# A change to a kernel

A Trainium2 kernel in raw Bass. Each change is traced through the code before it is run; then its result is given, and at the end why.

## The inputs

From the reference program:

~~~python
kernel_name = 'mk_seq_postln_d2_jaxref_r8_359c28'
~~~

The reference program's inputs, by name, type and shape:

~~~text
L0_attn_x: float32 [4, 512, 256]
L0_attn_Wq: float32 [256, 256]
L0_attn_Wk: float32 [256, 256]
L0_attn_Wv: float32 [256, 256]
L0_attn_Wp: float32 [256, 256]
L0_attn_bp: float32 [256]
L0_ffn_router_w: float32 [256, 8]
L0_ffn_router_b: float32 [8]
L0_ffn_expert_w: float32 [8, 256, 256]
L0_ffn_expert_b: float32 [8, 256]
L0_ffn_out_w: float32 [256, 256]
L0_ffn_out_b: float32 [256]
L1_attn_w_q: float32 [256, 2048]
L1_attn_w_kv: float32 [256, 1024]
L1_attn_w_dense: float32 [2048, 256]
L1_ffn_router_w: float32 [8, 256]
L1_ffn_w1: float32 [1024, 256]
L1_ffn_b1: float32 [1024]
L1_ffn_w2: float32 [256, 1024]
L1_ffn_b2: float32 [256]
~~~

## The kernel

This version passes the check below. Parts that the changes do not touch are left out, as marked.

~~~python
from contextlib import ExitStack
import concourse.bass as bass
from concourse import mybir
F32 = mybir.dt.float32
BF16 = mybir.dt.bfloat16
ALU = mybir.AluOpType
ACT = mybir.ActivationFunctionType
AX = mybir.AxisListType
P = 128
E = 256
KE = E // P
NB = 4
TOK = 512
TT = TOK // P
NT = NB * TT
HEADS = 16
D0 = E // HEADS
D1 = 128
NH = NB * HEADS
VC = D0 + 1
NX = 8
# ... lines 22 to 25 left out
CH = 1024
NCH = 19
# ... lines 28 to 31 left out
S_OFF = {1: 0, 0: 256, 2: 384, 3: 768}
S_COLS = 1280
# ... lines 34 to 50 left out
DVE_X = 5
# ... lines 52 to 81 left out
POOL_HALVES = {slot - 3: half for slot, half in enumerate(
    (n, part) for n in range(NCH) for part in range(2) if part == 1 or n % 2 == 0)}
SPLIT_AT = {n: slot for slot, (n, part) in POOL_HALVES.items() if part == 1}
ACT_HIGH = {SPLIT_AT[n] - 1: n for n in range(1, NCH, 2)}
# ... lines 86 to 98 stand in the diff
    steps = []
    for n in range(NF + AHEAD):
# ... lines 101 to 103 left out
            steps.append(("outputs", n - AHEAD))
    return steps
# ... lines 106 to 112 stand in the diff
    with ctx:
        def sb(name, shape, dt=F32):
# ... lines 115 to 117 left out
        def ds(start, size):
            return slice(start, start + size)
# ... lines 120 to 122 left out
        w_hi = sb("w_hi", [P, NCH * CH + HEADS * NX], BF16)
        w_lo = sb("w_lo", [P, NCH * CH + HEADS * NX], BF16)
        wqkv_hi = sb("wqkv_hi", [P, KE, 3 * E], BF16)
        wqkv_lo = sb("wqkv_lo", [P, KE, 3 * E], BF16)
        scr = sb("scr", [P, 16384])
        att = sb("att", [P, 4 * S_COLS])
# ... lines 129 to 133 left out
        ones_b = sb("ones_b", [P, P], BF16)
# ... lines 135 to 140 left out
        rw_f = sb("rw_f", [P, 2, KE * NX])
        rw_hi = sb("rw_hi", [P, 2, KE * NX], BF16)
        rw_lo = sb("rw_lo", [P, 2, KE * NX], BF16)
# ... lines 144 to 163 left out
        def dense_rows(w):
            return w[:, WD:WD + HEADS * DW].rearrange("p (h c) -> p h c", c=DW)
        def chunk_at(w, n):
            if n in DENSE_CHUNKS:
                first = 4 * (n - DENSE_CHUNKS[0])
                return dense_rows(w)[:, first:first + 4, 0:E]
            return w[:, ds(n * CH + (HEADS * NX if n > DENSE_CHUNKS[-1] else 0), CH)]
        def staged(n):
            part = stage[:, ds((n % 2) * CH, CH)]
            return part.rearrange("p (h c) -> p h c", c=E) if n in DENSE_CHUNKS else part
# ... lines 174 to 180 stand in the diff
        v1_hi, v1_lo = w_hi[:, 2048:3072], w_lo[:, 2048:3072]
        ps_hi = [w_hi[:, 3072:3072 + S_COLS], wqkv_hi[:, :, :].rearrange("p k n -> p (k n)")[:, 0:S_COLS]]
        ps_lo = [w_lo[:, 3072:3072 + S_COLS], wqkv_lo[:, :, :].rearrange("p k n -> p (k n)")[:, 0:S_COLS]]
# ... lines 184 to 200 left out
        future, ident_s, future_s = [scr[:, 7968 + 64 * i:8032 + 64 * i].bitcast(BF16) for i in range(3)]
        mask_b, mask_s = past[:, 0, :], past[:, 1, :]
        v_tok = scr[:, 7168:7424]
        v_pos = [scr[:, 7424 + 272 * i:7696 + 272 * i].rearrange("p (u k d) -> p u k d", u=4, d=VC) for i in range(2)]
        probs = [att[:, 2 * S_COLS * i:2 * S_COLS * (i + 1)] for i in range(2)]
# ... lines 206 to 211 stand in the diff
        def tiles(base, n, width, dt=F32):
            return [scr[:, base + width * i:base + width * (i + 1)].bitcast(dt) if dt != F32
                    else scr[:, base + width * i:base + width * (i + 1)] for i in range(n)]
        rcc = scr[:, 7168:7168 + NH * TT].rearrange("p (u q) -> p u q", q=TT)
# ... lines 216 to 233 left out
        after = s_sb[1][:, 384:1280]
# ... lines 235 to 244 left out
        bank = [ctx.enter_context(nc.psum_tensor(f"bank{i}", [P, 512], F32)) for i in range(8)]
# ... lines 246 to 254 left out
        ch_done = sem("ch_done")
        eb_ready = sem("eb_ready")
# ... lines 257 to 288 left out
        ld_fold = sem("ld_fold")
# ... lines 290 to 298 left out
        def _(sp):
# ... lines 300 to 307 left out
            sp.dma_start(consts[:, P:CONSTS], const_d[:, P:CONSTS]).then_inc(ld_c, 16)
            sp.dma_start(xt_f[:, 1, :], x_t_d[:, 1, :]).then_inc(ld_x[1], 16)
            sp.wait_ge(w_lo_d, KE)
            for cc in range(2):
                sp.dma_start(stage[:, cc * CH:cc * CH + CH], wall_d[:, cc * CH:cc * CH + CH]).then_inc(ld_ch[cc], 16)
            sp.wait_ge(c_ready, C_ALL)
# ... lines 314 to 323 left out
            def load_small(i):
                if i == 0:
                    sp.dma_start(bp_bc[:, :], bp_d.partition_broadcast(P)).then_inc(ld_bp, 16)
                else:
                    sp.dma_start(*small[i - 1]).then_inc(ld_b, 16)
            def load_x(b):
                sp.wait_ge(x_lo_d, x_pieces(b - 1))
                sp.dma_start(xt_f[:, b % 2, :], x_t_d[:, b, :]).then_inc(ld_x[b % 2], 16)
            def load_chunk(cc):
                sp.wait_ge(ch_done, cc - 1)
                sp.dma_start(stage[:, (cc % 2) * CH:(cc % 2) * CH + CH],
                             wall_d[:, cc * CH:cc * CH + CH]).then_inc(ld_ch[cc % 2], 16)
            def v_out(g):
                sp.wait_ge(a["vt"], g + 1)
                sp.dma_start(v_dram[g * P:(g + 1) * P, :], v_tok).then_inc(v_wr, 16)
            def v_back(g):
                hold(sp, a["pv"], 3 * (g - 1))
                sp.wait_ge(v_wr, 16 * (g + 1))
# ... lines 342 to 345 left out
            for p in SLOTS:
# ... lines 347 to 360 left out
                if p == EB_SLOT:
                    sp.wait_ge(eb_ready, 1)
                    sp.wait_ge(a["vp"], NT)
                    for q in range(4):
# ... lines 365 to 370 stand in the diff
                    sp.wait_ge(*ready)
                    sp.dma_start_transpose(dst[u % 2][:, :].rearrange("p (b q) -> p b q", q=P), src[u % 2]
# ... lines 373 to 383 stand in the diff
                sp.dma_start_transpose(
                    chosen_t[:, b * TT * TOK:(b + 1) * TT * TOK].rearrange("p (b q) -> p b q", q=P),
                    chosen[:, b * TT * TOK:(b + 1) * TT * TOK]).then_inc(turned_picks[b], 16)
            for t, n in DEVIATIONS:
                if t < ALONE:
                    sp.wait_ge(e["x"], t + n)
                else:
                    sp.wait_ge(e["xl"], t - ALONE + 1)
                sp.dma_start(out_d[:, t:t + n, :],
                             x_tok[:, t * E:(t + n) * E].rearrange("p (t e) -> p t e", e=E)).then_inc(out_done, 16)
            sp.wait_ge(out_done, 16 * len(DEVIATIONS))
        @block.tensor
        def _(pe):
            def mm3(out, l_hi, l_lo, r_hi, r_lo, start, stop, check=False):
# ... lines 398 to 403 stand in the diff
            def l0_project(g):
                pe.wait_ge(x_lo_d, 1 if g == 0 else x_pieces(g // TT + 1))
                hold(pe, a["plo"], 2 * g)
                hold(pe, a["vc"], g - 3)
                for k, (hi, lo) in enumerate(tokens(g)):
# ... lines 409 to 422 left out
            def l0_stack(g, which):
# ... lines 424 to 440 left out
                last.then_inc(a[("tq", "tk")[which]], 1)
            def l0_scores(p, chunk):
# ... lines 443 to 448 left out
                for i, (qt, col) in enumerate(S_CHUNKS[chunk]):
# ... lines 450 to 459 left out
                    for h in range(2):
                        last = pe.matmul(out[h][:, col:col + w], q_stack[g % 2][half(h), ds(j * TOK + qt * P, P)],
                                         k_stack[g % 3][half(h), ds(j * TOK, w)], start=False, stop=True,
                                         skip_group_check=True)
                        if i == len(S_CHUNKS[chunk]) - 1:
                            last.then_inc(a["s"], 1)
            def l0_row_maxima(p):
# ... lines 467 to 471 left out
                pe.matmul(bank[2][:, :], ident_b[:, :], q_stack[g % 2][:, ds(j * TOK, TOK)], start=True, stop=False,
                          skip_group_check=True)
# ... lines 474 to 477 left out
            def l0_turned_scores(p, chunk):
# ... lines 479 to 482 left out
                for i, (kt, col) in enumerate(K_CHUNKS[chunk]):
# ... lines 484 to 492 left out
                    for h in range(2):
                        last = pe.matmul(out[h][:, col:col + w], k_stack[g % 3][half(h), ds(j * TOK + kt * P, P)],
                                         q_max[p % 2][half(h), kt * P:TOK], start=False, stop=True,
                                         skip_group_check=True)
                        if i == len(K_CHUNKS[chunk]) - 1:
                            last.then_inc(a["st"], 1)
            def l0_context(g, chunk):
# ... lines 500 to 510 left out
                last.then_inc(a["pv"], 1)
            def l0_context_turns(g):
                pe.wait_ge(a["pve"], g + 1)
                for qt in range(TT):
                    last = pe.transpose(bank[6][:, qt * P:(qt + 1) * P], ctx_t[:, qt * P:(qt + 1) * P], ident_f)
                last.then_inc(a["ct"], 1)
# ... lines 517 to 522 stand in the diff
                        l0_turned_scores(p, chunk)
                    if chunk == 0 and j == 0 and 0 <= g - 1 < NT:
                        l0_context(g - 1, 2)
# ... lines 526 to 537 left out
                    for what, t in early(p, chunk):
# ... lines 539 to 545 left out
                        elif what == "first":
                            if t == 0:
                                pe.wait_ge(ch_done, 1)
# ... lines 549 to 573 left out
            def first_project(t):
                pe.wait_ge(m["tlo"], TURNS.index(("cc", t)) + 1)
# ... lines 576 to 584 stand in the diff
                pe.wait_ge(m["r1"], min(TT * (b + 1) + 1, NT))
                for t in range(TT):
                    hi, lo = tb_hi[(TT * b + t) % TB], tb_lo[(TT * b + t) % TB]
                    for k in range(KE):
                        ks = slice(k * NX, (k + 1) * NX)
# ... lines 590 to 593 left out
            def experts(t, p):
# ... lines 595 to 601 left out
                if p == 0:
                    hold(pe, m["ge"], 4 * t)
                    for q in (1, 2, 3, 0):
                        rows = slice(32 * q, 32 * q + 3)
# ... lines 606 to 614 left out
            pe.wait_ge(ch_done, NCH)
            pe.wait_ge(eb_moved, 12 * 16)
            pe.wait_ge(a["vc"], NT)
            def l1_project(which, g, j=0):
# ... lines 619 to 633 left out
                else:
                    for k in range(KE):
                        base = WKV + k * 1024 + (g % 4) * P if which == "k" else WQ + k * 2048 + (g % 4) * TOK + j * P
                        last = mm3(out[:, :], w_hi[:, ds(base, P)], w_lo[:, ds(base, P)],
                                   xt_hi[:, k, ds(tok, TOK)], xt_lo[:, k, ds(tok, TOK)],
                                   k == 0, k == KE - 1)
# ... lines 640 to 645 stand in the diff
                    pe.wait_ge(m["ge"], 4 * NT)
                    l1_project("k", 0)
# ... lines 648 to 693 left out
            def turned_span(pt, kt, q0, n):
                first = S_OFF[q0] // P + kt
                blocks = pt[:, :].rearrange("p (b q) -> p b q", q=P)
                return blocks[:, first:first + 3 * (n - 1) + 1:3, :]
            def l1_pv(g, j):
# ... lines 699 to 704 left out
                for kt, q0, n in L1_SPANS:
                    vs = ds(vb + kt * P, P)
                    out = bank[6][:, q0 * P:(q0 + n) * P].rearrange("p (b q) -> p b q", q=P)
                    hi, lo = turned_span(pt_hi[j % 2], kt, q0, n), turned_span(pt_lo[j % 2], kt, q0, n)
                    pe.matmul(out, v1_hi[:, vs], hi, start=(kt, q0) == (0, 0), stop=False, skip_group_check=True)
# ... lines 710 to 732 stand in the diff
                    cs = ds(cb + hd * TOK, P)
                    ws = slice(WD + hd * DW, WD + (hd + 1) * DW)
                    last = mm3(out, ct_hi[:, cs], ct_lo[:, cs], w_hi[:, ws], w_lo[:, ws], hd == 0, hd == HEADS - 1, True)
                    if hd == 0:
                        for k in range(KE):
                            xs, ks = ds((g - TT) * P, P), slice(k * NX, (k + 1) * NX)
                            mm3(out[:, E:DW], xt_hi[:, k, xs], xt_lo[:, k, xs], router_hi[:, ks], router_lo[:, ks],
                                False, False, True)
                return last
# ... lines 742 to 748 stand in the diff
                if part == 1:
                    last.then_inc(c["o"], 1)
            def last_dense(t, h0, h1):
                if t == DONE + 1 and h0 == 0:
                    pe.wait_ge(c["od"], t)
                    pe.wait_ge(e["lgc"], DONE)
                pe.wait_ge(c["clo"], HEADS * (NB - 1) + h1)
# ... lines 756 to 758 left out
            def add_rows(t):
                pe.matmul(bank[DENSE_BANKS[t % TT]][:, 0:E], ident_f, x_tok[:, t * E:(t + 1) * E], start=False, stop=True,
                          skip_group_check=True).then_inc(e["sum"], 1)
            def l1_group(g, dense):
                for j in range(4):
# ... lines 764 to 771 left out
                    if is_last(g) and j >= 2:
                        if j == 2:
                            pe.wait_ge(c["plo"], NH)
                        last_dense(DONE, 6 * (j - 2), 6 * (j - 1))
                    if behind >= 2:
# ... lines 777 to 787 stand in the diff
                        l1_scores(*((g, j + 1) if j < 3 else (g + 1, 0)), 1)
            pe.wait_ge(m["tlo"], len(TURNS))
# ... lines 790 to 803 left out
            def ranks():
# ... lines 805 to 810 left out
                pe.matmul(rank, ones_b[:, :], half_x.unsqueeze(1).to_broadcast([P, 2, P]), start=True, stop=False,
                          skip_group_check=True)
                pe.matmul(rank, upper_b[:, :], picks[:, :, :], start=False, stop=False, skip_group_check=True)
                pe.wait_ge(e["cntb"], 1)
                pe.matmul(rank[:, 0:P], count_b[:, 0:P], past_b, start=False, stop=False, skip_group_check=True)
# ... lines 816 to 825 stand in the diff
                    pe.wait_ge(e["rlo"], t // TT + 1)
                    if t == 0:
                        pe.wait_ge(e["iotad"], 1)
                cs = slice(t * E + k * P, t * E + (k + 1) * P)
# ... lines 830 to 843 left out
            def outputs(i):
                pe.wait_ge(e["hlo"], i + 1)
                for t in range(TT):
                    ts = slice(t * P, (t + 1) * P)
                    ws = slice(W2 + i * E, W2 + (i + 1) * E)
                    last = mm3(bank[2 + t // 2][:, (t % 2) * E:(t % 2 + 1) * E], h_hi[i % HB][:, ts],
                               h_lo[i % HB][:, ts], w_hi[:, ws], w_lo[:, ws],
# ... lines 851 to 857 stand in the diff
                if t >= 8:
                    if t - 8 in SHARED:
# ... lines 860 to 873 stand in the diff
            l1_pv(NT - 1, 2)
            last_dense(DONE + 1, 0, 13)
            last_dense(DONE + 3, 0, 13)
            l1_pv(NT - 1, 3)
            for t, head in ((DONE, 12), (DONE + 1, 13), (DONE + 2, 12), (DONE + 3, 13)):
                last_dense(t, head, HEADS - 1)
            for t in range(DONE, NT):
                last_dense(t, HEADS - 1, HEADS)
            pe.wait_ge(e["lgc"], NT)
# ... lines 883 to 891 stand in the diff
                    gather(k, t)
            for what, i in ffn_steps():
                if what == "hidden":
# ... lines 895 to 905 stand in the diff
                return act.activation(out, in_, ACT.Copy)
            def w_high(k):
                act.wait_ge(ld_w[k], 16)
                copy(wqkv_hi[:, k, :], wqkv_f[:, k * 3 * E:(k + 1) * 3 * E]).then_inc(w_hi_d, 1)
# ... lines 910 to 917 left out
            def parts(ap):
                return ap.rearrange("p (c d) -> p c d", d=D0)
            def l0_parts_high(g):
                hold(act, a["tk"], g - 1)
                act.wait_ge(a["proj"], g + 1)
                copy(q_tok[g % 2][:, :, Q_HI:Q_HI + D0], parts(bank[6][:, 0:E])).then_inc(a["phi"], 1)
                copy(k_tok[g % 2][:, :, K_HI:K_HI + D0], parts(bank[6][:, E:2 * E])).then_inc(a["phi"], 1)
# ... lines 925 to 929 left out
            def l0_query_maxima(p):
                hold(act, a["st"], 6 * (p - 1))
                act.wait_ge(a["nm"], p + 1)
                copy(q_max[p % 2], bank[2][:, :]).then_inc(a["qt"], 1)
# ... lines 934 to 941 left out
            def l0_context(g):
                act.wait_ge(a["pv"], 3 * g + 3)
                copy(ctx_t, bank[6][:, :]).then_inc(a["pve"], 1)
# ... lines 945 to 947 left out
            def weights_high(n):
                act.wait_ge(ld_ch[n % 2], 16 * (n // 2 + 1))
                copy(chunk_at(w_hi, n), staged(n)).then_inc(ch_hi[n % 2], 1)
# ... lines 951 to 1005 left out
            def l1_high(which, g, j=0):
                half = (g % 2) * TOK
                if which == "q":
                    hold(act, c["s"], 12 * g + 3 * j - 3)
                    hold(act, c["proj"], 4 * g + j + 1)
                    copy(qt_hi[j % 2], bank[4][:, :]).then_inc(c["phi"], 1)
                elif which == "k":
                    hold(act, c["kv"], 2 * g + 1)
                    copy(k1_hi[:, ds(half, TOK)], bank[5][:, :]).then_inc(c["kvh"], 1)
                else:
                    hold(act, c["kv"], 2 * g + 2)
                    copy(v1_hi[:, ds(half, TOK)], bank[5][:, :]).then_inc(c["kvh"], 1)
# ... lines 1018 to 1047 left out
            def l1_context_high(g, j):
# ... lines 1049 to 1051 left out
                copy(ct_hi[:, ds(at, TOK)], bank[6][:, :]).then_inc(c["chi"], 1)
            def l1_group(g):
                for j in range(4):
# ... lines 1055 to 1060 left out
                        l1_high("q", *((g, j + 2) if j < 2 else (g + 1, j - 2)))
                    if behind >= 2:
# ... lines 1063 to 1072 stand in the diff
                copy(row_hi[:, rows], x_tok[:, rows]).then_inc(e["rhi"], 1)
            for g in range(NT):
# ... lines 1075 to 1083 left out
            copy(count_b, bank[5][:, 0:2 * P]).then_inc(e["cntb"], 1)
            act.wait_ge(c["rstd"], DONE + 1)
# ... lines 1086 to 1089 left out
            copy(row_hi[:, DONE * E:NT * E], x_tok[:, DONE * E:NT * E]).then_inc(e["rhi"], 1)
# ... lines 1091 to 1093 left out
            for k in range(KE):
                act.wait_ge(e["buf"], k + 1)
                copy(xt_hi[:, k, 0:TOK], bank[(3, 6)[k]][:, :]).then_inc(e["bhi"], 1)
            for n in range(NF):
# ... lines 1098 to 1101 left out
                copy(h_hi[n % HB], hf[n % HB]).then_inc(e["hhi"], 1)
            for i in range(2):
                act.wait_ge(e["y"], NF + i)
                copy(y_hi[:, 2 * i * E:2 * (i + 1) * E], bank[2 + i][:, :]).then_inc(e["yhi"], 1)
            def share(t):
                i = SHARED.index(t)
                act.wait_ge(e["z"], t + 1)
                act.wait_ge(e["gates"], 1)
                hold(act, e["add"], i - 1)
                act.activation(y_share[i % 2], bank[BACK_BANKS[t % 8]][:, 0:E], ACT.Copy, scale=g1[:, t:t + 1]
                               ).then_inc(e["shr"], 1)
            def norms(t0, n):
                act.wait_ge(e["rstd"], DEVIATIONS.index((t0, n)) + 1)
                for t in range(t0, t0 + n):
# ... lines 1116 to 1128 stand in the diff
            def __init__(self, eng, semaphore, base):
                self.eng, self.sem, self.base, self.n = eng, semaphore, base, 0
            def __call__(self, ins):
                ins.then_inc(self.sem, 1)
                self.n += 1
                hold(self.eng, self.sem, self.base + self.n)
        def router_max(dve, chain, logits, n, lgd):
            w = n * NX
            chain(dve.tensor_reduce(r1c[:, 2, 0:n], logits, AX.X, ALU.max))
            dve.tensor_tensor(rt[:, 0, 0:w].rearrange("p (t x) -> p t x", x=NX), logits,
                              r1c[:, 2, 0:n].unsqueeze(2).to_broadcast([P, n, NX]), ALU.subtract).then_inc(lgd, 1)
# ... lines 1140 to 1164 left out
        def _(dve):
            def low(out, bank_cols, hi):
                return dve.tensor_tensor(out, bank_cols, hi, ALU.subtract)
# ... lines 1168 to 1171 left out
            def w_low(k):
                dve.wait_ge(w_hi_d, k + 1)
                low(wqkv_lo[:, k, :], wqkv_f[:, k * 3 * E:(k + 1) * 3 * E], wqkv_hi[:, k, :]).then_inc(w_lo_d, 1)
# ... lines 1175 to 1180 left out
            def parts(ap):
# ... lines 1182 to 1239 left out
            def turned_low(kind, t):
# ... lines 1241 to 1248 left out
                low(lo, kt(bank[turn_bank(i)][:, 0:E]), hi).then_inc(m["tlo"], 1)
            chain = Chain(dve, m["dve"], 0)
            def context(t):
                b, q = t // TT, t % TT
                if t >= 2:
                    dve.wait_ge(m["tp"], TURNS.index(("cc", t - 2)) + 1)
                dve.tensor_tensor(cc[t % 2].rearrange("p (h d) -> p h d", d=D0),
# ... lines 1256 to 1262 stand in the diff
                if which == 1 and t % TT == 0:
                    dve.wait_ge(xb_done, 2 * (t // TT + 1))
                if which == 2:
                    dve.wait_ge(m["xb"], t + 1)
                dve.tensor_tensor(rows, bank[2 if which == 1 else 3][:, 0:E], rows, ALU.add).then_inc(m[f"r{which}"], 1)
                dve.wait_ge(m[f"r{which}"], t + 1)
                chain(dve.bn_stats(stats[:, slot, :], rows))
                dve.bn_aggr(mv[:, slot, :], stats[:, slot, :]).then_inc(m[f"agg{which}"], 1)
            def norm(t, which):
                rows = x_tok[:, t * E:(t + 1) * E]
                slot = 2 * (which - 1) + t % 2
                dve.wait_ge(m[f"rstd{which}"], t + 1)
                dve.tensor_scalar(rows, rows, mv[:, slot, 0:1], rstd[:, slot:slot + 1], ALU.subtract, ALU.mult
                                  ).then_inc(m[f"x{which}"], 1)
            def sums_inverse(half):
                heads = slice(half * NH // 2, (half + 1) * NH // 2)
# ... lines 1279 to 1282 left out
            def route(b):
                dve.wait_ge(m["lg"], b + 1)
                tiles_b = slice(b * TT, (b + 1) * TT)
                dve.tensor_tensor(lg[:, tiles_b, :], bank[2][:, 0:TT * NX].rearrange("p (t x) -> p t x", x=NX),
                                  rb_bc[:, :].unsqueeze(1).to_broadcast([P, TT, NX]), ALU.add).then_inc(m["lgc"], 1)
# ... lines 1288 to 1293 left out
            def gate(b):
# ... lines 1295 to 1300 left out
                dve.tensor_tensor(gates[:, tiles_b, :], row(1), wide(3), ALU.mult).then_inc(m["gates"], 1)
# ... lines 1302 to 1345 left out
            def mix(t, p):
# ... lines 1347 to 1352 left out
                for x in range(2 * p, min(2 * p + 2, DVE_X)):
                    part = ge[p][:, (x % 2) * E:(x % 2 + 1) * E]
# ... lines 1355 to 1427 left out
            def l1_context_low(g, j):
# ... lines 1429 to 1431 left out
                low(ct_lo[:, ds(at, TOK)], bank[6][:, :], ct_hi[:, ds(at, TOK)]).then_inc(c["clo"], 1)
            def l1_join(t):
                rows = x_tok[:, ds(t * E, E)]
                i = 0
                hold(dve, c["o"], t + 1)
                dve.tensor_tensor(rows, bank[7][:, 0:E], rows, ALU.add).then_inc(c["od"], 1)
                dve.tensor_copy(lg[:, t, :], bank[7][:, E:DW]).then_inc(e["lgc"], 1)
                hold(dve, c["od"], t + 2)
                dve.bn_stats(stats[:, i, :], rows).then_inc(c["st"], 1)
                hold(dve, c["st"], t + 1)
                dve.bn_aggr(mv[:, i, :], stats[:, i, :]).then_inc(c["mv"], 1)
            def l1_norm(t):
                rows = x_tok[:, ds(t * E, E)]
# ... lines 1445 to 1463 stand in the diff
                    behind = 4 * g + j if is_first(g) else 2
                    ahead = 3 - j if is_last(g) else 4
# ... lines 1466 to 1475 left out
                        maxima(c, *((g, j + 1) if j < 3 else (g + 1, 0)), 0, D1 ** -0.5)
                    if 0 < g < NT - 1 and j < 2:
# ... lines 1478 to 1487 stand in the diff
            maxima(c, 0, 0, 0, D1 ** -0.5)
            l1_group(0, False)
# ... lines 1490 to 1498 left out
            first, second = [picks[:, k * NT:(k + 1) * NT, :] for k in range(2)]
# ... lines 1500 to 1519 left out
            dve.wait_ge(e["lgc"], DONE)
# ... lines 1521 to 1527 left out
            for t in range(DONE, NT):
                dve.wait_ge(c["o"], t + 1)
                dve.tensor_copy(lg[:, t, :], bank[DENSE_BANKS[t % TT]][:, E:DW]).then_inc(e["lgc"], 1)
# ... lines 1531 to 1533 left out
            for k in range(2):
                ks = slice(k * NT, (k + 1) * NT)
# ... lines 1536 to 1548 left out
            def deviation(t):
                i, rows = t - DONE, bank[DENSE_BANKS[t % TT]][:, 0:E]
                dve.wait_ge(e["sum"], i + 1)
                dve.bn_stats(stats[:, i, :], rows).then_inc(c["st"], 1)
                dve.wait_ge(c["st"], t + 1)
# ... lines 1554 to 1561 stand in the diff
            dve.wait_ge(e["rhi"], NB)
            low(row_lo[:, rows], x_tok[:, rows], row_hi[:, rows]).then_inc(e["rlo"], 1)
            dve.wait_ge(c["rstd"], DONE + 1)
# ... lines 1565 to 1574 left out
            dve.tensor_tensor(g1[:, :], kept[:, 0:NT], r1c[:, 3, :], ALU.mult).then_inc(e["gates"], 1)
            for k in range(KE):
                dve.wait_ge(e["bhi"], k + 1)
                low(xt_lo[:, k, 0:TOK], bank[(3, 6)[k]][:, :], xt_hi[:, k, 0:TOK]).then_inc(e["blo"], 1)
            for n in range(NF):
                dve.wait_ge(e["hhi"], n + 1)
                low(h_lo[n % HB], hf[n % HB], h_hi[n % HB]).then_inc(e["hlo"], 1)
            for i in range(2):
                dve.wait_ge(e["yhi"], i + 1)
                cols = slice(2 * i * E, 2 * (i + 1) * E)
                low(y_lo[:, cols], bank[2 + i][:, :], y_hi[:, cols]).then_inc(e["ylo"], 1)
            def add(t):
                rows = x_tok[:, t * E:(t + 1) * E]
# ... lines 1588 to 1590 left out
                dve.scalar_tensor_tensor(rows, bank[BACK_BANKS[t % 8]][:, 0:E], g1[:, t:t + 1], rows,
                                         ALU.mult, ALU.add).then_inc(e["yr"], 1)
                dve.wait_ge(e["yr"], i)
            def measure(t):
                if t in SHARED:
                    dve.wait_ge(e["add"], SHARED.index(t) + 1)
                chain(dve.bn_stats(stats_t[:, t, :], x_tok[:, t * E:(t + 1) * E]))
                dve.bn_aggr(mv_t[:, t, :], stats_t[:, t, :]).then_inc(e["agg"], 1)
            def last_norm(t):
                rows = x_tok[:, t * E:(t + 1) * E]
                dve.wait_ge(e["rstd"], DEVIATIONS.index((t, 1)) + 1)
# ... lines 1602 to 1611 left out
        def _(pool):
            pool.memset(ones_b[:, :], 1.0).then_inc(c_ready, 1)
# ... lines 1614 to 1649 left out
            def l0_split_maxima(p):
                pool.wait_ge(a["max"], 6 * (p + 1))
                hold(pool, a["nm"], p - 1)
                rest, first = nm_r[:, p % 2, :, :], nm0[:, p % 2, :, :]
# ... lines 1654 to 1659 left out
            def add_bias(i):
# ... lines 1661 to 1664 left out
                rows = x_tok[:, 2 * i * E:2 * (i + 1) * E].rearrange("p (t e) -> p t e", e=E)
# ... lines 1666 to 1711 left out
            def mix(t, p):
# ... lines 1713 to 1717 left out
                for x in range(max(2 * p, DVE_X), 2 * p + 2):
                    share = pc[t % 2] if x == DVE_X else pc_x[x % 2]
# ... lines 1720 to 1734 left out
            def add_out_bias(t):
                rows = x_tok[:, t * E:(t + 1) * E]
# ... lines 1737 to 1753 left out
            def l1_group(g, dense):
                for j in range(4):
# ... lines 1756 to 1758 left out
                    for qt in L1_ORDER:
                        at = slice(S_OFF[qt], S_OFF[qt] + (qt + 1) * P)
                        pool.tensor_scalar(ps_hi[j % 2][:, at], s_sb[j % 2][:, at], rr[:, j % 2, qt:qt + 1], 1.0,
                                           ALU.mult, ALU.mult).then_inc(c["row"], 1)
# ... lines 1763 to 1766 left out
            def rows_low(b):
                rows = slice(b * TT * E, (b + 1) * TT * E)
# ... lines 1769 to 1774 left out
            def gated_bias(t):
                rows = x_tok[:, t * E:(t + 1) * E]
# ... lines 1777 to 1779 left out
                pool.tensor_tensor(rows, rows, b2g[t % 2], ALU.add).then_inc(e["xb"], 1)
# ... lines 1781 to 1784 left out
            def deviations(t0, n):
                ts = slice(t0, t0 + n)
                pool.wait_ge(e["agg"], max(MEASURES.index(t) for t in range(t0, t0 + n)) + 1)
# ... lines 1788 to 1794 left out
            def add_share(t):
                rows, i = x_tok[:, t * E:(t + 1) * E], SHARED.index(t)
                pool.wait_ge(e["xb"], t + 1)
# ... lines 1798 to 1809 stand in the diff
    import numpy as np
    import concourse.bacc as bacc
    from concourse.bass_utils import run_bass_kernel_spmd
    v = {n: np.asarray(x) for n, x in inputs.items()}
    def rows(w):
# ... lines 1815 to 1845 left out
~~~

## The check

Each version is built for the chip and then run in the instruction-level simulator with its race detector on. The run must end, and the outputs must be finite and agree with the reference within bounds. A version can fail by a data race, a semaphore race, a deadlock, NaN or inf, wrong values, a read of memory that it has not written, or a refusal by the build. The simulator fills memory that was never written with NaN and refuses most reads of bytes that still belong to an earlier tile.

## Change 1, to the kernel above

~~~diff
--- before.py
+++ after.py
@@ -86,13 +86,14 @@
 AHEAD = 2
 HB = AHEAD + 1
 FILL = 6
+FIRST_FILL, MIX_FILL = (4, 7), 7
 DENSE_BANKS = (4, 7, 0, 1)
 TURN_BANKS = (2, 3, 5, 2)
 BACK_BANKS = (4, 6, 7, 5, 0, 1, 2, 3)
 DONE = NT - TT
-SHARED = (1, 4, 7, 10, 13)
-JOINED = (0, 2, 3, 5, 6, 8, 9, 11, 12, 14, 15)
-MEASURES = (0, 2, 3, 1, 5, 6, 4, 8, 7, 9, 11, 10, 12, 14, 13, 15)
+SHARED = (1, 3, 5, 7, 9)
+JOINED = (0, 2, 4, 6, 8, 10, 11, 12, 13, 14, 15)
+MEASURES = (0, 2, 1, 4, 3, 6, 5, 8, 7, 10, 9, 11, 12, 13, 14, 15)
 DEVIATIONS = ((0, 4), (4, 4), (8, 4), (12, 2), (14, 1), (15, 1))
 ALONE = 14
 def ffn_steps():
@@ -106,7 +107,7 @@
 WP, OUTW, EXPW, WQ, WKV, WD, W1, W2 = 0, 512, CH, 5 * CH, 9 * CH, 11 * CH, 15 * CH + HEADS * NX, 17 * CH + HEADS * NX
 DW = E + NX
 DENSE_CHUNKS = range(11, 15)
-FOLD_FROM, FOLD_LOADS = 12, 32
+MEAN_AT, FOLD_AT = 1, range(6, 14)
 FAR = -1e30
 def build(nc, x_tok_d, x_t_d, wqkv_d, wall_d, const_d, bp_d, outb_d, b2_d, rb_d, eb_d, rw0_d, rw1_d, b1_d, out_d):
     ctx = ExitStack()
@@ -174,7 +175,6 @@
         spare = past[:, :, :].rearrange("p i c -> p (i c)").bitcast(F32)
         router_f, rstd_x = spare[:, 0:KE * NX], spare[:, 32:32 + NT]
         router_hi, router_lo = [spare[:, 16 + 8 * i:24 + 8 * i].bitcast(BF16) for i in range(2)]
-        wd_t = [scr[:, 4096 + 2048 * i:6144 + 2048 * i].bitcast(BF16).rearrange("p (b q) -> p b q", q=P) for i in range(2)]
         qt_hi = [w_hi[:, TOK * i:TOK * (i + 1)] for i in range(2)]
         qt_lo = [w_lo[:, TOK * i:TOK * (i + 1)] for i in range(2)]
         k1_hi, k1_lo = w_hi[:, 1024:2048], w_lo[:, 1024:2048]
@@ -206,6 +206,8 @@
         v_dram = nc.dram_tensor("v_by_token", (NB * TOK, E), F32, kind="Internal").ap()
         wqkv_f = scr[:, 14336:14336 + KE * 3 * E]
         stage = scr[:, 14336:16384]
+        wd_t = [part.bitcast(BF16).rearrange("p (b q) -> p b q", q=P)
+                for part in (att[:, S_COLS:S_COLS + 2048], stage)]
         eb_f = scr[0:16, 6400:6528]
         eb_p = scr[0:16, 6528:6720].bitcast(BF16).rearrange("p (i d) -> p i d", i=3)
         eb_r = scr[0:16, 6720:6976].rearrange("p (i d) -> p i d", i=2)
@@ -365,6 +367,12 @@
                         for i in range(3):
                             sp.dma_start(eb3[32 * q + i:32 * q + i + 1, :], eb_p[4 * q:4 * q + 4, i, :]
                                          ).then_inc(eb_moved, 16)
+            sp.wait_ge(ch_done, NCH)
+            sp.wait_ge(a["pv"], 3 * NT)
+            for hd in range(HEADS):
+                for part, w in enumerate((w_hi, w_lo)):
+                    sp.dma_start_transpose(wd_t[part][:, KE * hd:KE * (hd + 1), :], w[:, ds(WD + hd * DW, E)]
+                                           ).then_inc(ld_fold, 16)
             def l1_turns(u):
                 hold(sp, c["pv"], u - 1)
                 for src, dst, ready in ((ps_hi, pt_hi, (c["row"], 4 * u + 4)), (ps_lo, pt_lo, (c["tlo"], u + 1))):
@@ -373,11 +381,6 @@
                                            ).then_inc(l1_turned[u % 2], 16)
             for u in range(NH):
                 l1_turns(u)
-                for hd in range(HEADS):
-                    for part, w in enumerate((w_hi, w_lo)):
-                        if (2 * hd + part) // 3 + 1 == u:
-                            sp.dma_start_transpose(wd_t[part][:, KE * hd:KE * (hd + 1), :],
-                                                   w[:, ds(WD + hd * DW, E)]).then_inc(ld_fold, 16)
             sp.wait_ge(c["o"], NT)
             for b in range(NB):
                 sp.wait_ge(e["pick"], TT * (b + 1))
@@ -398,6 +401,10 @@
                 pe.matmul(out, l_hi, r_hi, start=start, stop=False, skip_group_check=check)
                 pe.matmul(out, l_hi, r_lo, start=False, stop=False, skip_group_check=check)
                 return pe.matmul(out, l_lo, r_hi, start=False, stop=stop, skip_group_check=check)
+            def keep_busy(n, out):
+                for _ in range(n):
+                    pe.matmul(out[:, :], ones_b[:, :], ones_b[:, :].unsqueeze(1).to_broadcast([P, TT, P]),
+                              start=True, stop=True)
             def tokens(g):
                 t0 = g * P
                 return [(xt_hi[:, k, ds(t0, P)], xt_lo[:, k, ds(t0, P)]) for k in range(KE)]
@@ -517,6 +524,8 @@
             def l0_slot(p):
                 g, j = divmod(p, 2)
                 for chunk in range(3):
+                    if p == -2 and chunk < len(FIRST_FILL):
+                        keep_busy(FIRST_FILL[chunk], bank[3])
                     if 0 <= p + 2 < NP:
                         l0_scores(p + 2, chunk)
                     if 0 <= p < NP:
@@ -576,9 +585,33 @@
                 hold(pe, m["r1"], t)
                 hold(pe, m["lgc"], (t - 1) // TT)
                 project(bank[2][:, 0:E], ta_hi[t % 2], ta_lo[t % 2], WP).then_inc(m["o1"], 1)
+            def router_mean():
+                for i, part in enumerate((rw_hi, rw_lo)):
+                    for k in range(KE):
+                        last = pe.matmul(bank[3][:, E:DW], ones_b[:, :], part[:, 1, k * NX:(k + 1) * NX],
+                                         start=(i == 0 and k == 0), stop=(i == 1 and k == KE - 1), skip_group_check=True)
+                last.then_inc(e["mean"], 1)
+            def fold_router(heads):
+                pe.wait_ge(ld_fold, 16 * 2 * HEADS)
+                for hd in heads:
+                    for k in range(KE):
+                        ks = slice(k * NX, (k + 1) * NX)
+                        last = mm3(bank[3][:, E + hd * NX:E + (hd + 1) * NX], wd_t[0][:, hd * KE + k, :],
+                                   wd_t[1][:, hd * KE + k, :], router_hi[:, ks], router_lo[:, ks], k == 0, k == KE - 1, True)
+                if heads[-1] == HEADS - 1:
+                    last.then_inc(e["fold"], 1)
             def second_project(t):
                 pe.wait_ge(m["tlo"], TURNS.index(("cm", t)) + 1)
                 hold(pe, m["r2"], t)
+                if t == MEAN_AT:
+                    router_mean()
+                if t == MEAN_AT + 1:
+                    pe.wait_ge(e["router"], 1)
+                if t in FOLD_AT:
+                    first = 2 * FOLD_AT.index(t)
+                    fold_router(range(first, first + 2))
+                if t == FOLD_AT[-1] + 1:
+                    pe.wait_ge(e["folded"], 1)
                 project(bank[3][:, 0:E], tc_hi[t % 2], tc_lo[t % 2], OUTW).then_inc(m["o2"], 1)
             def logits(b):
                 pe.wait_ge(m["tlo"], TURNS.index(("x1", TT * b + TT - 1)) + 1)
@@ -640,6 +673,8 @@
                 last.then_inc(c["proj" if which == "q" else "kv"], 1)
             for n in STEPS[len(EARLY):]:
                 here, ahead, behind = 0 <= n < NT, n + LEAD + 1, n - 1
+                if n == 0:
+                    keep_busy(MIX_FILL, bank[6])
                 if 0 <= n + LEAD < NT:
                     turn_mix("x1", n + LEAD)
                 if n == NT:
@@ -710,23 +745,6 @@
                     pe.matmul(out, v1_hi[:, vs], lo, start=False, stop=False, skip_group_check=True)
                     last = pe.matmul(out, v1_lo[:, vs], hi, start=False, stop=(kt == TT - 1), skip_group_check=True)
                 last.then_inc(c["pv"], 1)
-            def router_mean():
-                pe.wait_ge(eb_ready, 1)
-                for i, part in enumerate((rw_hi, rw_lo)):
-                    for k in range(KE):
-                        last = pe.matmul(bank[7][:, 0:NX], ones_b[:, :], part[:, 1, k * NX:(k + 1) * NX],
-                                         start=(i == 0 and k == 0), stop=(i == 1 and k == KE - 1))
-                last.then_inc(e["mean"], 1)
-            def fold_router(heads):
-                pe.wait_ge(e["router"], 1)
-                pe.wait_ge(ld_fold, 16 * FOLD_LOADS)
-                for hd in heads:
-                    for k in range(KE):
-                        ks = slice(k * NX, (k + 1) * NX)
-                        last = mm3(bank[7][:, hd * NX:(hd + 1) * NX], wd_t[0][:, hd * KE + k, :], wd_t[1][:, hd * KE + k, :],
-                                   router_hi[:, ks], router_lo[:, ks], k == 0, k == KE - 1, True)
-                if heads[-1] == HEADS - 1:
-                    last.then_inc(e["fold"], 1)
             def dense_heads(out, g, heads):
                 cb = ((g // 4 + 1) % 2) * HEADS * TOK + (g % 4) * P
                 for hd in heads:
@@ -742,7 +760,6 @@
             def l1_dense(g, part):
                 hold(pe, c["clo"], HEADS * (g // TT) - (HEADS // 2 if part == 0 else 0))
                 if part == 0:
-                    pe.wait_ge(e["folded"], 1)
                     hold(pe, c["od"], g - TT + 1)
                     hold(pe, e["lgc"], g - TT)
                 last = dense_heads(bank[7][:, 0:DW], g, range(part * HEADS // 2, (part + 1) * HEADS // 2))
@@ -777,11 +794,6 @@
                         l1_pv(*((g, j - 2) if j >= 2 else (g - 1, j + 2)))
                     if 0 < g < NT - 1 and j < 2:
                         l1_project("kv"[j], g + 1)
-                    if u == TT:
-                        router_mean()
-                    if FOLD_FROM <= u < 4 * TT:
-                        first = 4 * (u - FOLD_FROM)
-                        fold_router(range(first, first + 4))
                     if dense and j >= 2:
                         l1_dense(g, j - 2)
                     if ahead >= 1:
@@ -816,10 +828,6 @@
                 pe.matmul(rank[:, P:2 * P], count_b[:, 0:P], same_b, start=False, stop=False, skip_group_check=True)
                 pe.matmul(rank[:, P:2 * P], count_b[:, P:2 * P], past_b, start=False, stop=True, skip_group_check=True
                           ).then_inc(e["rank"], 1)
-            def keep_busy(n):
-                for _ in range(n):
-                    pe.matmul(bank[6][:, :], ones_b[:, :], ones_b[:, :].unsqueeze(1).to_broadcast([P, TT, P]),
-                              start=True, stop=True)
             def gather(k, t):
                 if k == 0:
                     pe.wait_ge(e["pick"], t + 1)
@@ -851,7 +859,7 @@
                                i == 0 and t % 2 == 0, i == NF - 1 and t % 2 == 1, True)
                     if t == TT - 1 or (t == 1 and i == NF - 1):
                         last.then_inc(e["y"], 1)
-            def give_back(t, parts):
+            def give_back(t):
                 out = bank[BACK_BANKS[t % 8]][:, 0:E]
                 if t % TT == 0:
                     pe.wait_ge(turned_picks[t // TT], 16)
@@ -860,14 +868,13 @@
                         pe.wait_ge(e["shr"], SHARED.index(t - 8) + 1)
                     else:
                         pe.wait_ge(e["yr"], JOINED.index(t - 8) + 1)
-                for i in parts:
+                for i in range(TT):
                     if t == 0 and i % 2 == 0:
                         pe.wait_ge(e["ylo"], i // 2 + 1)
                     back = chosen_t[:, t * TOK + i * P:t * TOK + (i + 1) * P]
                     pe.matmul(out, back, y_hi[:, i * E:(i + 1) * E], start=(i == 0), stop=False)
                     last = pe.matmul(out, back, y_lo[:, i * E:(i + 1) * E], start=False, stop=(i == TT - 1))
-                if i == TT - 1:
-                    last.then_inc(e["z"], 1)
+                last.then_inc(e["z"], 1)
             pe.wait_ge(c["max"], 3 * NH)
             iota_rows()
             last_dense(DONE + 2, 0, 12)
@@ -883,9 +890,9 @@
             for t in range(DONE, NT):
                 add_rows(t)
             ranks()
-            keep_busy(FILL)
-            for k in range(KE):
-                for t in range(DONE):
+            keep_busy(FILL, bank[6])
+            for t in range(DONE):
+                for k in range(KE):
                     gather(k, t)
             for k in range(KE):
                 for t in range(DONE, NT):
@@ -895,11 +902,8 @@
                     hidden(i)
                 else:
                     outputs(i)
-            for parts in (0, 1), (2, 3):
-                for t in range(TT):
-                    give_back(t, parts)
-            for t in range(TT, NT):
-                give_back(t, range(TT))
+            for t in range(NT):
+                give_back(t)
         @block.scalar
         def _(act):
             def copy(out, in_):
@@ -1063,10 +1067,6 @@
                         l1_context_high(*((g, j - 2) if j >= 2 else (g - 1, j + 2)))
                     if 0 < g < NT - 1 and j < 2:
                         l1_high("kv"[j], g + 1)
-                    if u == 4 * TT:
-                        act.wait_ge(e["fold"], 1)
-                        copy(dense_rows(w_hi)[:, :, E:DW], bank[7][:, 0:HEADS * NX].rearrange("p (h c) -> p h c", c=NX)
-                             ).then_inc(e["fhi"], 1)
             def rows_high(b):
                 rows = slice(b * TT * E, (b + 1) * TT * E)
                 act.wait_ge(c["x"], TT * (b + 1))
@@ -1116,13 +1116,10 @@
                     rows = x_tok[:, t * E:(t + 1) * E]
                     act.activation(rows, rows, ACT.Identity, bias=shift_t[:, t:t + 1], scale=rstd_t[:, t:t + 1]
                                    ).then_inc(e["x"], 1)
-            share(1)
-            share(4)
+            for t in SHARED:
+                share(t)
             norms(0, 4)
-            share(7)
-            share(10)
             norms(4, 4)
-            share(13)
             norms(8, 4)
             norms(12, 2)
         class Chain:
@@ -1256,7 +1253,26 @@
                                   ctx0[:, b * HEADS:(b + 1) * HEADS, q, 0:D0],
                                   rcc[:, b * HEADS:(b + 1) * HEADS, q:q + 1].to_broadcast([P, HEADS, D0]), ALU.mult
                                   ).then_inc(m["cc"], 1)
+            def center_router():
+                dve.wait_ge(e["mean"], 1)
+                chain = Chain(dve, e["dve"], 0)
+                for k in range(KE):
+                    ks = slice(k * NX, (k + 1) * NX)
+                    chain(dve.scalar_tensor_tensor(router_f[:, ks], bank[3][:, E:DW], -1.0 / E, rw_f[:, 1, ks],
+                                                   ALU.mult, ALU.add))
+                chain(dve.tensor_copy(router_hi[:, :], router_f[:, :]))
+                dve.tensor_tensor(router_lo[:, :], router_f[:, :], router_hi[:, :], ALU.subtract).then_inc(e["router"], 1)
+            def folded():
+                rows = bank[3][:, E:E + HEADS * NX].rearrange("p (h c) -> p h c", c=NX)
+                dve.wait_ge(e["fold"], 1)
+                dve.tensor_copy(dense_rows(w_hi)[:, :, E:DW], rows).then_inc(e["fhi"], 1)
+                dve.wait_ge(e["fhi"], 1)
+                low(dense_rows(w_lo)[:, :, E:DW], rows, dense_rows(w_hi)[:, :, E:DW]).then_inc(e["folded"], 1)
             def joined(t, which):
+                if which == 2 and t == MEAN_AT:
+                    center_router()
+                if which == 2 and t == FOLD_AT[-1]:
+                    folded()
                 rows = x_tok[:, t * E:(t + 1) * E]
                 slot = 2 * (which - 1) + t % 2
                 dve.wait_ge(m[f"o{which}"], t + 1)
@@ -1445,19 +1461,6 @@
                 hold(dve, c["rstd"], t + 1)
                 dve.tensor_scalar(rows, rows, mv[:, 0, 0:1], rstd_x[:, t:t + 1], ALU.subtract, ALU.mult
                                   ).then_inc(c["x"], 1)
-            def center_router():
-                dve.wait_ge(e["mean"], 1)
-                chain = Chain(dve, e["dve"], 0)
-                for k in range(KE):
-                    ks = slice(k * NX, (k + 1) * NX)
-                    chain(dve.scalar_tensor_tensor(router_f[:, ks], bank[7][:, 0:NX], -1.0 / E, rw_f[:, 1, ks],
-                                                   ALU.mult, ALU.add))
-                chain(dve.tensor_copy(router_hi[:, :], router_f[:, :]))
-                dve.tensor_tensor(router_lo[:, :], router_f[:, :], router_hi[:, :], ALU.subtract).then_inc(e["router"], 1)
-            def folded_low():
-                dve.wait_ge(e["fhi"], 1)
-                low(dense_rows(w_lo)[:, :, E:DW], bank[7][:, 0:HEADS * NX].rearrange("p (h c) -> p h c", c=NX),
-                    dense_rows(w_hi)[:, :, E:DW]).then_inc(e["folded"], 1)
             def l1_group(g, dense):
                 for j in range(4):
                     u = 4 * g + j
@@ -1478,10 +1481,6 @@
                         l1_low("kv"[j], g + 1)
                     if g > TT and j == 0:
                         l1_norm(g - TT - 1)
-                    if u == TT + 1:
-                        center_router()
-                    if u == 4 * TT:
-                        folded_low()
                     if dense and j == 3:
                         l1_join(g - TT)
             dve.sem_inc(c["od"], 1)
@@ -1554,8 +1553,8 @@
                 dve.bn_aggr(mv[:, i, :], stats[:, i, :]).then_inc(c["mv"], 1)
             for t in range(DONE):
                 choose(t)
-                if t in (3, 4, 5, 6):
-                    deviation(DONE + t - 3)
+                if t in (1, 2, 3, 4):
+                    deviation(DONE + t - 1)
             for t in range(DONE, NT):
                 choose(t)
             rows = slice(DONE * E, NT * E)
@@ -1798,12 +1797,12 @@
                 pool.wait_ge(e["shr"], i + 1)
                 pool.tensor_tensor(rows, rows, y_share[i % 2], ALU.add).then_inc(e["add"], 1)
             add_share(1)
-            add_share(4)
+            add_share(3)
+            add_share(5)
             deviations(0, 4)
             add_share(7)
-            add_share(10)
+            add_share(9)
             deviations(4, 4)
-            add_share(13)
             for t0, n in DEVIATIONS[2:]:
                 deviations(t0, n)
 def kernel(**inputs):
~~~

### Trace

1. The hunks in order.
 - Constants: `FIRST_FILL`, `MIX_FILL`, new `SHARED`, `JOINED`, `MEASURES`; `MEAN_AT = 1`, `FOLD_AT = range(6, 14)`.
 - `wd_t` moves from `scr[4096:8192]` to `att[S_COLS:S_COLS+2048]` and `stage`.
 - SP: the 32 fold transposes move ahead of `l1_turns`, behind `ch_done` and `a["pv"]`.
 - PE: `keep_busy` takes a bank and runs in `bank[3]` at p == -2 and `bank[6]` at n == 0. `router_mean` and `fold_router` move to `second_project` and from `bank[7]` to `bank[3]` columns E and up. The `eb_ready` wait and the `folded` wait of `l1_dense` go.
 - PE tail: gathers become t-outer, and `give_back` is no longer split.
 - ACT: the `fhi` copy goes; the `share` calls move ahead of `norms`.
 - DVE: `center_router` and `folded` move to `joined(…, 2)`; `deviation` runs at t = 1..4.
 - Pool: `add_share` is reordered.

2. `wd_t` shapes. 2048 fp32 columns become 4096 bf16, which is 32 blocks of 128, and KE * HEADS = 32. `att` has 5120 columns and the part ends at 1280 + 2048 = 3328. `stage` has 2048 columns. Both fit.

3. Are those bytes still in use? `stage` takes chunks until `ch_done` reaches NCH, which SP awaits. `probs` lies in `att`, and SP awaits `a["pv"]` of 3 * NT = 48, the last layer-0 context. Uses of `att` on left-out lines cannot be examined.

4. Fold loads: 16 heads * 2 parts * 16 = 512, and `pe.wait_ge(ld_fold, 16 * 2 * HEADS)` asks for 512. All transposes are issued on the SP queue, one stream. The count closes.

5. `router_mean` lost its `eb_ready` wait. PE has already passed `pe.wait_ge(eb_moved, 12 * 16)`, and SP starts those DMAs only after `sp.wait_ge(eb_ready, 1)`. Whatever `eb_ready` ordered for PE is still ordered.

6. Router operands: at t = 2 PE waits `e["router"]`, and folds start at t = 6. `fold_router` itself need not wait. Eight trips of two heads cover heads 0 to 15; at t = 13 `heads[-1]` is 15 and `e["fold"]` is incremented. PE waits `e["folded"]` at t = 14, before layer-1 dense.

7. Accumulation flags in `bank[3]`. At t = 1 the mean group finishes, then `project(bank[3][:, 0:E], ...)` starts and clears bits, not data. Each fold group (six matmuls per head) also finishes before the next start. Head 15 occupies columns 256 + 120 to 383, inside 512. The values survive.

8. Can another engine touch `bank[3]` meanwhile? PE at t = 1 does:
 - `hold(pe, m["r2"], t)`, so DVE has finished the join of tile 0;
 - `router_mean()`, whose last matmul increments `e["mean"]`;
 - at once `project(bank[3][:, 0:E], tc_hi[t % 2], tc_lo[t % 2], OUTW).then_inc(m["o2"], 1)`.
 Nothing between the last two waits for DVE; the `e["router"]` wait stands only at t = 2.

9. DVE at `joined(1, 2)` calls `center_router()` before `dve.wait_ge(m[f"o{which}"], t + 1)`. Its first lines are `dve.wait_ge(e["mean"], 1)` and a `scalar_tensor_tensor` reading `bank[3][:, E:DW]`. So the read is ordered after the mean matmuls, and the project's matmuls into columns 0:E of the same bank are issued right after those. `o2` is awaited by DVE after this read, and PE awaits `router` after its write.

10. Do disjoint columns save it? The bytes differ (0:256 against 256:264), but both use all 128 partitions of one 2 KiB bank. The Trainium skill's PSUM page says that a TensorE write and a VectorE read of one bank and quadrant at once raise a collision, disjoint columns included, and tells authors to guard by bank and quadrant. The unchanged tail fits that rule: `pe.wait_ge(e["lgc"], NT)` stands before `add_rows`, although DVE reads E:DW there and `add_rows` writes 0:E.

11. The same pattern recurs at t = 13. PE runs `fold_router(range(14, 16))`, increments `e["fold"]`, and goes on to `project(bank[3][:, 0:E])`. DVE in `folded()` waits only `e["fold"]`, then reads `bank[3][:, E:E + HEADS * NX]` twice. PE waits `e["folded"]` only at t = 14. The second pair is unordered. The middle trips, t = 6 to 12, are safe: the `r2` hold precedes the fold and DVE reads only after `o2`.

12. In the earlier form `bank[7]` held mean and fold, and `l1_dense` waited `e["folded"]` before writing it, so this conflict arrives with the move.

13. Deadlock check. At t = 1 DVE needs `mean`, which PE issues after `tlo` of ("cm", 1) and `r2` of 1. At t = 14 PE needs `folded`, which DVE gives in `joined(13, 2)` after `fold`. SP's transposes need `ch_done` and `pv`, neither of which comes from a fold. On the printed lines there is no cycle.

14. `keep_busy` in `bank[3]` at p = -2 reads `ones_b`, written by Pool's first memset; PE's wait on `c_ready` and the layer-0 users of `bank[3]` are left out. At n = 0 `bank[6]` is written after `pe.wait_ge(a["vc"], NT)`, whose incrementing line is left out. Neither is decided here.

15. Tail. `share(9)` has i = 4 and holds `e["add"]` at 3; Pool gives adds for 1, 3 and 5 before `deviations(0, 4)`. That call needs `agg` of 5 (tile 3 is at index 4), and the measures up to it need adds for 1 and 3 only. `deviations(4, 4)` needs 9 aggs, with tile 7 at index 8, and `add_share(7)` comes first. `give_back(9)` waits `shr` of 1, from tile 1; `give_back(10)` waits `yr` of 2, from tile 2. This closes.

16. Gathers write banks 3 and 6 alternately, with separate groups per bank; the t-outer order breaks no group. `give_back(0)` waits `ylo` for both halves, and later tiles follow it on PE.

17. Weighing: the first fault met is the unordered PE write of `bank[3][:, 0:E]` at t = 1 against the DVE read of `bank[3][:, E:DW]`. The missing order at t = 13 holds on every schedule. Values would probably be right otherwise. The forecast is a PSUM bank conflict reported as a data race.

Verdict before the run: it fails with a data race (chance of passing: 14 in 100).

### Result

The version failed with a data race.

~~~text
PsumBankConflict: PSUM bank conflict (core 0): DVE READ(bank3) and the earlier PE WRITE(bank3) both use PSUM bank 3, partitions 0-31, and nothing orders them: the earlier instruction is PE instruction #4173 and engine DVE is only synchronized with PE instructions through #4167.
Prior Instruction I-5812 :  PE Matmult out=[dt.float32@bank3_set:[[512, 128], [1, 256]]] in=[dt.bfloat16@w_hi_set+768:[[19584, 128], [1, 256]], dt.bfloat16@scr_set+1920:[[32768, 128], [1, 128]]] start_tensor_calc=False stop_tensor_calc=True tile_size=(128, 128) tile_position=(0, 0)  update:S[mix_o2]++1
Current Instruction I-13880 : DVE TensorCopy wait:S[ffn_fold]>=1 out=[dt.bfloat16@w_hi_set+11520:[[19584, 128], [264, 16], [1, 8]]] in=[dt.float32@bank3_set+256:[[512, 128], [1, 128]]]  update:S[ffn_fhi]++1
~~~

## Trying a fix

Step 11 found it. The message is the t = 13 pair: `folded`'s first copy waits `ffn_fold`, reaching PE #4167; `project` ends six matmuls later at #4173, incrementing `mix_o2`. Both DVE helpers must wait for `o2`, already awaited next; no PE wait is added.

~~~diff
--- before.py
+++ after.py
@@ -1270,11 +1270,11 @@
                 low(dense_rows(w_lo)[:, :, E:DW], rows, dense_rows(w_hi)[:, :, E:DW]).then_inc(e["folded"], 1)
             def joined(t, which):
+                rows = x_tok[:, t * E:(t + 1) * E]
+                slot = 2 * (which - 1) + t % 2
+                dve.wait_ge(m[f"o{which}"], t + 1)
                 if which == 2 and t == MEAN_AT:
                     center_router()
                 if which == 2 and t == FOLD_AT[-1]:
                     folded()
-                rows = x_tok[:, t * E:(t + 1) * E]
-                slot = 2 * (which - 1) + t % 2
-                dve.wait_ge(m[f"o{which}"], t + 1)
                 if which == 1 and t % TT == 0:
                     dve.wait_ge(xb_done, 2 * (t // TT + 1))
~~~

DVE now reads mean and fold columns after that tile's projection, and `hold(pe, m["r2"], t)` keeps the next projection behind those reads. The projection clears bits, not the data in columns E and up. PE awaits `router` only at t = 2 and `folded` only at t = 14, after it has issued the projections of t = 1 and t = 13 that increment `o2`, so no cycle arises. The remaining risk is a hidden fault on left-out lines, such as another user of `att` or `past`; passing is more likely than not. Chance of passing: 72 in 100.

The patched version passed the check.

The pass confirms that the bank conflict is gone, and the patch cures it by making existing waits cover both reads; the version was not run on a chip. The t = 1 move was not tested alone. "Both DVE helpers must wait for `o2`" is too strong: PE could instead await `folded` before the t = 13 projection.

## Why change 1 failed

The rule that decides the case is that two engines on one PSUM bank and quadrant need an order, even where their columns are disjoint; it comes from the Trainium skill's PSUM page. Before the change, mean and fold lay in `bank[7]`, and `l1_dense` awaited `e["folded"]` before writing there. A chip could be harmed too: the page gives wrong read data and a collision error for such an overlap.

The trace in hindsight. Step 11 decided it, resting on the bank rule of step 10. Step 17 is false in "the first fault met is the unordered PE write of `bank[3][:, 0:E]` at t = 1": the reported pair is at t = 13. No run reports the t = 1 pair of step 9, and why is not shown. The patched version has neither pair. Its pass also closes, for the checker, the doubts of steps 3 and 14 about left-out users of `att`, `bank[3]` and `bank[6]`. Step 16 rested on the unseen body of `gather`, and step 5 on unseen `early` steps.

To carry over. When a side result is moved into unused columns of a PSUM bank that TensorE keeps writing, check that each access to it by VectorE or ScalarE is ordered against every TensorE write to that bank and quadrant, the one right after the result included, whatever the columns.
